# Attention phase: Vector-engine side work regrouped around the scores steps, FP4 weight pieces loaded one ahead, Pool's first-trip weight splits run further ahead of its slots

A Trainium2 kernel in raw Bass, reviewed for correctness before it was run.

## The reference

~~~python
import numpy as np
import jax
import jax.numpy as jnp
def _softmax(x, axis=-1):
    return jax.nn.softmax(x, axis=axis)
def _gelu(x):
    return jax.nn.gelu(x, approximate=True)
def _silu(x):
    return jax.nn.silu(x)
def _sigmoid(x):
    return jax.nn.sigmoid(x)
def _layernorm(x, axis=-1, eps=1e-05):
    m = jnp.mean(x, axis=axis, keepdims=True)
    v = jnp.var(x, axis=axis, keepdims=True)
    return (x - m) / jnp.sqrt(v + eps)
def _scatter_add(tgt, idx, src, axis=0):
    return tgt.at[idx].add(src)
def _segment_sum(src, seg, n):
    return jax.ops.segment_sum(src, seg, n)
kernel_name = 'mk_sandwich_d1_jaxref_r8_cf1b76'
def setup_inputs(seed: int=0):
    np.random.seed(seed)
    _w = jnp.asarray
    def _L0_attn_setup():
        import jax, jax.numpy as jnp
        import numpy as np
        BATCH, SEQ, D_MODEL, N_HEADS, D_HEAD = (2, 256, 256, 16, 128)
        ATTN_SCALE = np.sqrt(D_HEAD).astype(np.float32)
        IGNORE = jnp.float32(-100000.0)
        key = jax.random.key(seed)
        ks = jax.random.split(key, 5)
        init = 1.0 / np.sqrt(D_MODEL)
        return {'x': jax.random.normal(ks[0], (BATCH, SEQ, D_MODEL), jnp.float32), 'W_Q': jax.random.normal(ks[1], (N_HEADS, D_MODEL, D_HEAD), jnp.float32) * init, 'W_K': jax.random.normal(ks[2], (N_HEADS, D_MODEL, D_HEAD), jnp.float32) * init, 'W_V': jax.random.normal(ks[3], (N_HEADS, D_MODEL, D_HEAD), jnp.float32) * init, 'W_O': jax.random.normal(ks[4], (N_HEADS, D_HEAD, D_MODEL), jnp.float32) * init, 'b_Q': jnp.zeros((N_HEADS, D_HEAD), jnp.float32), 'b_K': jnp.zeros((N_HEADS, D_HEAD), jnp.float32), 'b_V': jnp.zeros((N_HEADS, D_HEAD), jnp.float32), 'b_O': jnp.zeros((D_MODEL,), jnp.float32)}
    _L0_attn_in = _L0_attn_setup()
    def _L0_ffn_setup():
        import jax, jax.numpy as jnp
        import numpy as np
        BLOCK_SIZE = 32
        HIDDEN_SIZE = 256
        MLP_DIM = 2048
        NVFP4_LUT = jnp.array([0.0, 0.5, 1.0, 1.5, 2.0, 3.0, 4.0, 6.0, 0.0, -0.5, -1.0, -1.5, -2.0, -3.0, -4.0, -6.0], dtype=jnp.float32)
        def dequant_nvfp4(W_packed, scales, block=BLOCK_SIZE):
            N = W_packed.shape[0]
            low = W_packed & 15
            high = W_packed >> 4 & 15
            idx = jnp.stack([low, high], axis=-1).reshape(N, -1)
            vals = NVFP4_LUT[idx]
            K = vals.shape[1]
            vals = vals.reshape(N, K // block, block) * scales[:, :, None]
            return vals.reshape(N, K)
        key = jax.random.key(seed)
        ks = jax.random.split(key, 7)
        x = jax.random.normal(ks[0], (4, 32, HIDDEN_SIZE), dtype=jnp.float32)
        gate_W_packed = jax.random.randint(ks[1], (MLP_DIM, HIDDEN_SIZE // 2), 0, 32, dtype=jnp.int32)
        gate_scales = jax.random.uniform(ks[2], (MLP_DIM, HIDDEN_SIZE // BLOCK_SIZE), dtype=jnp.float32) * 0.1 + 0.001
        up_W_packed = jax.random.randint(ks[3], (MLP_DIM, HIDDEN_SIZE // 2), 0, 32, dtype=jnp.int32)
        up_scales = jax.random.uniform(ks[4], (MLP_DIM, HIDDEN_SIZE // BLOCK_SIZE), dtype=jnp.float32) * 0.1 + 0.001
        down_W_packed = jax.random.randint(ks[5], (HIDDEN_SIZE, MLP_DIM // 2), 0, 32, dtype=jnp.int32)
        down_scales = jax.random.uniform(ks[6], (HIDDEN_SIZE, MLP_DIM // BLOCK_SIZE), dtype=jnp.float32) * 0.1 + 0.001
        return {'x': x, 'gate_W_packed': gate_W_packed, 'gate_scales': gate_scales, 'up_W_packed': up_W_packed, 'up_scales': up_scales, 'down_W_packed': down_W_packed, 'down_scales': down_scales}
    _L0_ffn_in = _L0_ffn_setup()
    _d = {'L0_attn_x': _L0_attn_in['x'], 'L0_attn_W_Q': _L0_attn_in['W_Q'], 'L0_attn_W_K': _L0_attn_in['W_K'], 'L0_attn_W_V': _L0_attn_in['W_V'], 'L0_attn_W_O': _L0_attn_in['W_O'], 'L0_attn_b_Q': _L0_attn_in['b_Q'], 'L0_attn_b_K': _L0_attn_in['b_K'], 'L0_attn_b_V': _L0_attn_in['b_V'], 'L0_attn_b_O': _L0_attn_in['b_O'], 'L0_ffn_gate_W_packed': _L0_ffn_in['gate_W_packed'], 'L0_ffn_gate_scales': _L0_ffn_in['gate_scales'], 'L0_ffn_up_W_packed': _L0_ffn_in['up_W_packed'], 'L0_ffn_up_scales': _L0_ffn_in['up_scales'], 'L0_ffn_down_W_packed': _L0_ffn_in['down_W_packed'], 'L0_ffn_down_scales': _L0_ffn_in['down_scales']}
    _x0 = _d['L0_attn_x']
    _d['L0_attn_x'] = jax.random.normal(jax.random.fold_in(jax.random.key(seed), 1), (16, 256, 256), dtype=_x0.dtype)
    del _x0
    return _d
def reference(L0_attn_x, L0_attn_W_Q, L0_attn_W_K, L0_attn_W_V, L0_attn_W_O, L0_attn_b_Q, L0_attn_b_K, L0_attn_b_V, L0_attn_b_O, L0_ffn_gate_W_packed, L0_ffn_gate_scales, L0_ffn_up_W_packed, L0_ffn_up_scales, L0_ffn_down_W_packed, L0_ffn_down_scales):
    def _L0_attn_ref(x, W_Q, W_K, W_V, W_O, b_Q, b_K, b_V, b_O):
        import jax, jax.numpy as jnp
        import numpy as np
        BATCH, SEQ, D_MODEL, N_HEADS, D_HEAD = (2, 256, 256, 16, 128)
        ATTN_SCALE = np.sqrt(D_HEAD).astype(np.float32)
        IGNORE = jnp.float32(-100000.0)
        q = jnp.einsum('bpd,hde->bphe', x, W_Q) + b_Q
        k = jnp.einsum('bpd,hde->bphe', x, W_K) + b_K
        v = jnp.einsum('bpd,hde->bphe', x, W_V) + b_V
        scores = jnp.einsum('bqhe,bkhe->bhqk', q, k) / ATTN_SCALE
        S = x.shape[1]
        causal = jnp.tril(jnp.ones((S, S), bool))
        scores = jnp.where(causal, scores, IGNORE)
        attn = jax.nn.softmax(scores, axis=-1)
        z = jnp.einsum('bkhe,bhqk->bqhe', v, attn)
        out = jnp.einsum('bqhe,hed->bqd', z, W_O) + b_O
        return out
    def _L0_ffn_ref(x, gate_W_packed, gate_scales, up_W_packed, up_scales, down_W_packed, down_scales):
        import jax, jax.numpy as jnp
        import numpy as np
        BLOCK_SIZE = 32
        HIDDEN_SIZE = 256
        MLP_DIM = 2048
        NVFP4_LUT = jnp.array([0.0, 0.5, 1.0, 1.5, 2.0, 3.0, 4.0, 6.0, 0.0, -0.5, -1.0, -1.5, -2.0, -3.0, -4.0, -6.0], dtype=jnp.float32)
        def dequant_nvfp4(W_packed, scales, block=BLOCK_SIZE):
            N = W_packed.shape[0]
            low = W_packed & 15
            high = W_packed >> 4 & 15
            idx = jnp.stack([low, high], axis=-1).reshape(N, -1)
            vals = NVFP4_LUT[idx]
            K = vals.shape[1]
            vals = vals.reshape(N, K // block, block) * scales[:, :, None]
            return vals.reshape(N, K)
        B, S, H = x.shape
        xt = x.reshape(B * S, H)
        Wg = dequant_nvfp4(gate_W_packed, gate_scales)
        Wu = dequant_nvfp4(up_W_packed, up_scales)
        Wd = dequant_nvfp4(down_W_packed, down_scales)
        gate = jnp.einsum('th,nh->tn', xt, Wg)
        up = jnp.einsum('th,nh->tn', xt, Wu)
        gelu = jnp.tanh(0.7978845608028654 * (gate + 0.044715 * gate ** 3)) * gate * 0.5 + gate * 0.5
        inter = gelu * up
        out = jnp.einsum('tn,hn->th', inter, Wd)
        return out.reshape(B, S, H)
    x = L0_attn_x
    x = x + _layernorm(_L0_attn_ref(_layernorm(x, axis=-1), L0_attn_W_Q, L0_attn_W_K, L0_attn_W_V, L0_attn_W_O, L0_attn_b_Q, L0_attn_b_K, L0_attn_b_V, L0_attn_b_O), axis=-1)
    x = x + _layernorm(_L0_ffn_ref(_layernorm(x, axis=-1), L0_ffn_gate_W_packed, L0_ffn_gate_scales, L0_ffn_up_W_packed, L0_ffn_up_scales, L0_ffn_down_W_packed, L0_ffn_down_scales), axis=-1)
    return x
_drawn_inputs = setup_inputs
def setup_inputs(seed=0):
    import zlib
    import numpy as np
    out = dict(_drawn_inputs(seed))
    spreads = {'L0_attn_b_Q': (0.0, 0.1),
     'L0_attn_b_K': (0.0, 0.1),
     'L0_attn_b_V': (0.0, 0.1),
     'L0_attn_b_O': (0.0, 0.1)}
    factors = {}
    for name, (base, spread) in spreads.items():
        noise = np.random.default_rng([zlib.crc32(name.encode()), seed]).standard_normal(out[name].shape)
        drawn = base * np.exp(spread * noise) if base else spread * noise
        out[name] = jnp.asarray(drawn.astype(out[name].dtype))
    for name, factor in factors.items():
        out[name] = (out[name] * factor).astype(out[name].dtype)
    return out
~~~

## The kernel before

This version passed the check below.

Parts that the change does not touch are left out, as marked.

~~~python
import concourse.bass as bass
from concourse import mybir
from contextlib import ExitStack
F32 = mybir.dt.float32
F32R = mybir.dt.float32r
I32 = mybir.dt.int32
F16 = mybir.dt.float16
ALU = mybir.AluOpType
ACT = mybir.ActivationFunctionType
P = 128
D = 256
KT = D // P
HEADS = 16
E = 128
SEQ = 256
CHUNK = 512
TT = CHUNK // P
TOKENS = 16 * SEQ
NCH = TOKENS // CHUNK
HG = 4
EPS = 1e-5
MASKED = -100000.0 * float(E) ** 0.5
SCALE = float(E) ** -0.5
MLP = 2048
NT = MLP // P
BLK = 32
PIECES = 3 * NT
PPS = PIECES // NCH
GELU_C = 0.7978845608028654
GELU_A = 0.044715
class Tally:
    def __init__(self, sem, value=0):
        self.sem, self.value = sem, value
    def add(self, ins, by=1):
        ins.then_inc(self.sem, by)
        self.value += by
        return self.value
PAIRS = [pair for h in range(0, HEADS, HG) for pair in (
# ... lines 39 to 41 left out
def attention_phase(nc, x_v, w_pairs, bq, bk, bv, bo, words_v, scales_v, x1_v, w4_v):
    with ExitStack() as ctx:
        def sb(name, shape, dt=F32):
            return ctx.enter_context(nc.sbuf_tensor(name, shape, dt))
        def sem(name):
            return ctx.enter_context(nc.semaphore(name))
# ... lines 48 to 50 left out
        RAW = 2
# ... lines 52 to 64 left out
        kT = [[sb(f"kT{i}_{s}", [P, CHUNK], F32R) for s in ("hi", "lo")] for i in range(2)]
        v = [sb(f"v_{s}", [P, TT, HG * E], F32R) for s in ("hi", "lo")]
        probs = [sb(f"probs{b}", [P, 384]) for b in range(2)]
        pT = [[sb(f"pT{b}_{s}", [P, 384], F32R) for s in ("hi", "lo")] for b in range(2)]
# ... lines 69 to 82 left out
        FB, UB = 3, 3
        fbank = [ctx.enter_context(nc.psum_tensor(f"fbank{i}", [P, 512], F32)) for i in range(FB)]
        ubank = [ctx.enter_context(nc.psum_tensor(f"ubank{i}", [P, 512], F32)) for i in range(UB)]
        obank = [ctx.enter_context(nc.psum_tensor(f"obank{i}", [P, 2, D], F32)) for i in range(2)]
# ... lines 87 to 96 left out
        s_xres = sem("x_res_loaded")
        s_res_used = sem("residual_added")
        s_stored = sem("x1_stored")
        s_var = sem("variance_ready")
# ... lines 101 to 116 left out
        s_dve_held = sem("dve_held")
        s_pool_held = sem("pool_held")
        s_dve = sem("dve_chain")
        def parts_of(pair):
            (kind, h), (other, _) = pair
            if kind == "q":
                return [p[:, h].rearrange("p m k e -> p m (k e)") for p in wqk_p]
            if kind == "v":
                return [p[:, h:h + 2].rearrange("p h k e -> p h (k e)") for p in wv_p]
            return [p[:, h:h + 2] for p in wo_p]
        def split_count(kind, h):
            return 1 + [(kind, h) in pair for pair in PAIRS].index(True)
        W4_SLOTS = [5, 6, 7, 10, 11, 13]
        X1_SLOTS = [0, 1, 2, 3, 4]
        NEXT_SLOTS = [8, 9, 10, 11]
        assert len(W4_SLOTS) == PPS
        FPC = 2 * HEADS + HEADS + (HEADS // HG) * TT + KT
        assert FPC % FB == 0
        UPC = 2 * HEADS
        FULL0 = KT + 2
        def step_plan(j):
            plan = [("q", j + 1), ("k", j + 1), ("pT", j)]
            if j == HEADS - 2:
                plan += [("xT", 0)]
            if j % HG == 0:
                plan += [("v", t) for t in range(TT)]
            if j > 0:
                plan += [("out", j - 1)]
            if j == HEADS - 2:
                plan += [("xT", 1)]
            if j < HEADS - 1:
                return plan + [("scores", j + 1), ("z", j)]
            return plan + [("z", j), ("scores", j + 1), ("out", j)]
        FULLS = ("q", "k", "v", "z", "xT")
        order = [(j, what) for j in range(HEADS) for what in step_plan(j)]
        place = {}
        for j, what in order:
            if what[0] in FULLS:
                group = j // HG if what[0] == "v" else 0
                place[what + (group,)] = len(place)
        assert len(place) == FPC
        def full_index(kind, n, group=0):
            return place[(kind, n, group)]
        block = ctx.enter_context(nc.Block())
        @block.sync
        def _(sp):
            sp.dma_start(x_in[:], x_v[:, 0:TT, :]).then_inc(s_x, 16)
            for n in range(len(PAIRS)):
                if n >= RAW:
                    sp.wait_ge(s_w_split, n - RAW + 1)
                sp.dma_start(raw[:, n % RAW], w_pairs[n]).then_inc(s_w[n % RAW], 16)
                if n == RAW - 1:
                    for dst, src in ((bias_q, bq), (bias_k, bk), (bias_v, bv)):
                        sp.dma_start(dst[:], src[:, :]).then_inc(s_bias, 16)
                    sp.dma_start(bias_o[:], bo.partition_broadcast(P)).then_inc(s_bias, 16)
                    sp.dma_start(x_res[:], x_v[:, 0:TT, :]).then_inc(s_xres, 16)
        @block.scalar
        def _(act):
            def split_hi(dst, bank, bias=None):
                if bias is None:
                    return act.activation(dst, bank, ACT.Copy)
                return act.activation(dst, bank, ACT.Identity, bias=bias)
            def full(n, dst, bank, bias=None):
                act.wait_ge(s_full, n + 1)
                split_hi(dst, bank, bias).then_inc(s_hi, 1)
# ... lines 182 to 184 left out
                act.activation(pr[:, 0:P], pr[:, 0:P], ACT.Exp, bias=nmax[i][b][:, 0:1],
                               scale=-1.0, accum_out=sums[i][b][:, 0:1])
                act.activation(pr[:, P:384], pr[:, P:384], ACT.Exp, bias=nmax[i][b][:, 1:2],
                               scale=-1.0, accum_out=sums[i][b][:, 1:2]).then_inc(s_exp, 1)
            for kt in range(KT):
                full(kt, xnT[0][:, kt, :], fbank[kt % FB][:])
            act.wait_ge(s_bias, 64)
            full(KT, qT[0][0][:], fbank[KT % FB][:], bias_q[:, 0:1])
            full(KT + 1, kT[0][0][:], fbank[(KT + 1) % FB][:], bias_k[:, 0:1])
            for b in range(2):
                exps(b, 0, b)
            def finish(c):
                act.wait_ge(s_res_used, c + 1)
                act.dma_start(x1_v[:, bass.ds(c * TT, TT), :], xn[:]).then_inc(s_stored, 16)
            def w4_store(n, k):
                act.wait_ge(s_w4_lo, n + 2)
                for part in range(2):
                    act.dma_start(w4_v[part][:, bass.ds(n, 1)],
                                  w4_p[k % 2][part][:].bitcast(F32).unsqueeze(1)).then_inc(s_w4_stored, 16)
            def w4_hi(n, k):
                act.wait_ge(s_w4, n + 1)
                act.wait_ge(s_w4_stored, n * 32 + 32)
                act.activation(w4_p[k % 2][0][:], w4[:], ACT.Copy).then_inc(s_w4_hi, 1)
            def w4_load(n):
                act.dma_start(words[:], words_v[:, bass.ds(n * P, P)]).then_inc(s_words, 16)
                act.dma_start(scale[:], scales_v[:, bass.ds(n * P, P)].unsqueeze(1).broadcast_to(
                    [P // 16, 16, P])).then_inc(s_words, 16)
            with act.Fori(0, NCH) as c:
                for j, what in order:
                    kind, m = what
                    if kind == "q" and j == 0:
                        act.wait_ge(s_xn, c + 1)
                        act.dma_start(x_in[:],
                                      x_v[:, bass.ds((c + 1) * TT, TT), :]).then_inc(s_x, 16)
                    if kind == "q" and j == 6:
                        finish(c)
                        act.dma_start(x_res[:],
                                      x_v[:, bass.ds(c * TT, TT), :]).then_inc(s_xres, 16)
                    if kind in FULLS:
                        i = full_index(kind, m, j // HG if kind == "v" else 0)
                        bank = fbank[(FULL0 + i) % FB][:]
                        n = c * FPC + (FULL0 + i)
                        h = m % HEADS
                        if kind == "q":
                            full(n, qT[h % 2][0][:], bank, bias_q[:, h:h + 1])
                        elif kind == "k":
                            full(n, kT[h % 2][0][:], bank, bias_k[:, h:h + 1])
                        elif kind == "v":
                            full(n, v[0][:, m, :], bank)
                        elif kind == "z":
                            full(n, zT[0][:], bank, bias_v[:, h:h + 1])
                        else:
                            full(n, xnT[0][:, m, :], bank)
                    elif kind == "pT":
                        for b in range(2):
                            u = 2 * m + b
                            act.wait_ge(s_pT, c * UPC + (u + 1))
                            split_hi(pT[b][0][:], ubank[u % UB][:, 0:384]).then_inc(s_pT_hi, 1)
                        for k, at in enumerate(W4_SLOTS):
                            if j == at + 2:
                                w4_store(c * PPS + k, k)
                        for k, at in enumerate(W4_SLOTS):
                            if j == at + 1:
                                w4_hi(c * PPS + k, k)
                        for k, at in enumerate(W4_SLOTS):
                            if j == at:
                                w4_load(c * PPS + k)
                    elif kind == "scores":
                        for b in range(2):
                            exps(c * UPC + (2 * m + b), m % 2, b)
            finish(NCH)
            act.wait_ge(s_stored, (NCH + 1) * 16)
            act.wait_ge(s_w4_stored, (PIECES + 2 - 1) * 32)
        @block.tensor
        def _(pe):
            def three(out, a, b, start, stop, skip=False):
                nc.tensor.matmul(out, a[0], b[0], start=start, stop=False, skip_group_check=skip)
                nc.tensor.matmul(out, a[0], b[1], start=False, stop=False, skip_group_check=skip)
                return nc.tensor.matmul(out, a[1], b[0], start=False, stop=stop,
                                        skip_group_check=skip)
            def bank_free(n):
# ... lines 266 to 272 left out
            def transpose_x(n, kt, bank):
                for t in range(TT):
                    last = nc.tensor.transpose(bank[:, t * P:(t + 1) * P],
                                               xn[:, t, kt * P:(kt + 1) * P], ident[:])
                last.then_inc(s_full, 1)
            def scores(i, b, bank):
# ... lines 279 to 301 left out
            with pe.Fori(0, NCH) as c:
                base = c * FPC
                for j, what in order:
                    kind, m = what
                    if kind in FULLS:
                        i = full_index(kind, m, j // HG if kind == "v" else 0)
                        bank = fbank[(FULL0 + i) % FB]
                        n = base + (FULL0 + i)
                    h = m % HEADS
                    if kind in ("q", "k"):
                        if kind == "q" and m < HEADS:
                            pe.wait_ge(s_w_split, split_count("k", m))
                        if kind == "q" and m == HEADS:
                            pe.wait_ge(s_lo, base + (FULL0 + full_index("xT", KT - 1) + 1))
                        project(n, bank[:], h, 0 if kind == "q" else 1)
                    elif kind == "xT":
                        bank_free(n)
# ... lines 319 to 321 left out
                    elif kind == "v":
                        if m == 0:
                            pe.wait_ge(s_w_split, split_count("v", j + HG - 1))
                        bank_free(n)
                        for kt in range(KT):
# ... lines 327 to 350 left out
                    elif kind == "z":
                        bank_free(n)
                        if m % HG == 0:
                            pe.wait_ge(s_lo, base + (FULL0 + full_index("v", TT - 1, m // HG) + 1))
                        e0 = (m % HG) * E
                        for b in range(2):
# ... lines 357 to 364 left out
                    elif kind == "out":
# ... lines 366 to 369 left out
                        for t in range(TT):
                            last = three(obank[t // 2][:, t % 2, :],
                                         [p[:, t * P:(t + 1) * P] for p in zT],
                                         [p[:, m, :] for p in wo_p],
                                         m == 0 and t % 2 == 0, m == HEADS - 1, skip=True)
                        if m == HEADS - 1:
                            last.then_inc(s_out, 1)
        @block.vector
        def _(dve):
            chain = Tally(s_dve)
            def after(ins, loop=None):
                chain.add(ins)
                dve.wait_ge(s_dve, chain.value if loop is None else loop + chain.value)
            def full(n, dst, hi, bank, bias=None):
                dve.wait_ge(s_hi, n + 1)
                if bias is None:
                    ins = dve.tensor_tensor(dst, bank, hi.bitcast(F32), ALU.subtract)
                else:
                    ins = dve.scalar_tensor_tensor(dst, bank, bias, hi.bitcast(F32),
                                                   ALU.add, ALU.subtract)
                ins.then_inc(s_lo, 1)
            def mask_scores(u, i, b, bank):
                dve.wait_ge(s_scores, u + 1)
                dve.sem_inc(s_dve_held, 1)
                for lo, hi, part in ((0, P, 0), (P, 384, 1)):
                    last = dve.tensor_tensor_reduce(
                        out=probs[b][:, lo:hi], in0=bank[:, lo:hi],
                        in1=mask[:, SEQ - (hi - lo):SEQ], scale=-SCALE, scalar=3.0e38,
                        op0=ALU.add, op1=ALU.min, accum_out=nmax[i][b][:, part:part + 1])
                last.then_inc(s_masked, 1)
            def invert_sums(u, i, b):
                dve.wait_ge(s_exp, u + 1)
                dve.reciprocal(rsum[i][b][:], sums[i][b][:]).then_inc(s_rsum, 1)
            def stats_of(src, t, loop):
                for i in (t, t + 1):
                    last = dve.bn_stats(stats[:, i, :], src[:, i, :])
                after(last, loop)
            def moments():
                dve.sem_inc(s_dve_held, 1)
                for t in range(TT):
                    last = dve.bn_aggr(mv[:, t, :], stats[:, t, :])
                last.then_inc(s_var, 1)
            def standardise(dst, src, t):
                for i in (t, t + 1):
                    last = dve.tensor_scalar(dst[:, i, :], src[:, i, :], mv[:, i, 0:1],
                                             rstd[:, i:i + 1], ALU.subtract, ALU.mult)
                return last
            def finish_x1(part, c, loop):
                if part in (0, 1):
                    stats_of(xn, 2 * part, loop)
                    if part == 1:
                        moments()
                elif part in (2, 3):
                    dve.wait_ge(s_rstd, c * 2 + 2)
                    after(standardise(xn, xn, 2 * (part - 2)), loop)
                elif part == 4:
                    dve.wait_ge(s_xres, c * 16 + 16)
                    dve.tensor_tensor(xn[:], xn[:], x_res[:], ALU.add).then_inc(s_res_used, 1)
            def norm_next_x(part, c, loop):
                if part in (0, 1):
                    dve.wait_ge(s_x, c * 16 + 32)
                    stats_of(x_in, 2 * part, loop)
                    if part == 1:
                        moments()
                elif part in (2, 3):
                    dve.wait_ge(s_rstd, c * 2 + 3)
                    dve.wait_ge(s_stored, c * 16 + 16)
                    last = standardise(xn, x_in, 2 * (part - 2))
                    if part == 3:
                        last.then_inc(s_xn, 1)
            def spread_codes(n, loop):
                dve.wait_ge(s_words, n * 32 + 32)
                after(dve.tensor_scalar(spread[:], words[:], 0xF0, 12, ALU.bitwise_and,
                                        ALU.logical_shift_left), loop)
                after(dve.scalar_tensor_tensor(spread[:], words[:], 0xF, spread[:],
                                               ALU.bitwise_and, ALU.bitwise_or), loop)
                dve.tensor_scalar(words[:], spread[:], 0x80008, 12, ALU.bitwise_and,
                                  ALU.logical_shift_left)
                after(dve.tensor_scalar(spread[:], spread[:], 0x70007, 9, ALU.bitwise_and,
                                        ALU.logical_shift_left), loop)
                after(dve.tensor_tensor(spread[:], spread[:], words[:], ALU.bitwise_or), loop)
            def dequantise(n):
                dve.wait_ge(s_w4_lo, n + 1)
                pair = spread[:].bitcast(F16).rearrange("p (w r) -> p r w", r=2)
                for r in range(2):
                    last = dve.scalar_tensor_tensor(w4[:, r, :], pair[:, r, :], 16384.0,
                                                    scale[:], ALU.mult, ALU.mult)
                last.then_inc(s_w4, 1)
            dve.memset(token[:, 0:1], 0.0).then_inc(s_out_used, 1)
            dve.wait_ge(s_x, 16)
            for t in (0, 2):
                stats_of(x_in, t, None)
            moments()
            dve.wait_ge(s_rstd, 1)
            for t in (0, 2):
                last = standardise(xn, x_in, t)
            last.then_inc(s_xn, 1)
            for kt in range(KT):
                full(kt, xnT[1][:, kt, :], xnT[0][:, kt, :], fbank[kt % FB][:])
            dve.wait_ge(s_bias, 64)
            full(KT, qT[0][1][:], qT[0][0][:], fbank[KT % FB][:], bias_q[:, 0:1])
# ... lines 471 to 474 left out
            for b in range(2):
                invert_sums(b, 0, b)
            per_step = 6 + 4 * PPS
            start = chain.value
            with dve.Fori(0, NCH) as c:
                base = c * FPC
                loop = c * per_step
                for j, what in order:
                    kind, m = what
                    h = m % HEADS
                    if kind in FULLS:
                        i = full_index(kind, m, j // HG if kind == "v" else 0)
                        bank = fbank[(FULL0 + i) % FB][:]
                        n = base + (FULL0 + i)
                        if kind == "q":
                            full(n, qT[h % 2][1][:], qT[h % 2][0][:], bank, bias_q[:, h:h + 1])
                        elif kind == "k":
                            full(n, kT[h % 2][1][:], kT[h % 2][0][:], bank, bias_k[:, h:h + 1])
                        elif kind == "v":
                            full(n, v[1][:, m, :], v[0][:, m, :], bank)
                        elif kind == "z":
                            full(n, zT[1][:], zT[0][:], bank, bias_v[:, h:h + 1])
                            if j in X1_SLOTS:
                                finish_x1(X1_SLOTS.index(j), c, loop)
                            elif j in NEXT_SLOTS:
                                norm_next_x(NEXT_SLOTS.index(j), c, loop)
                        else:
                            full(n, xnT[1][:, m, :], xnT[0][:, m, :], bank)
                    elif kind == "pT":
                        for b in range(2):
                            u = 2 * m + b
                            dve.wait_ge(s_pT_hi, c * UPC + (u + 1))
                            dve.tensor_tensor(pT[b][1][:], ubank[u % UB][:, 0:384],
                                              pT[b][0][:].bitcast(F32),
                                              ALU.subtract).then_inc(s_pT_lo, 1)
                        for k, at in enumerate(W4_SLOTS):
                            if j == at:
                                spread_codes(c * PPS + k, loop)
                    elif kind == "scores":
                        for b in range(2):
                            u = 2 * m + b
                            mask_scores(c * UPC + u, h % 2, b, ubank[(u % UPC) % UB])
                        for b in range(2):
                            invert_sums(c * UPC + (2 * m + b), h % 2, b)
                        if j in W4_SLOTS:
                            dequantise(c * PPS + W4_SLOTS.index(j))
                dve.wait_ge(s_out, c + 1)
                for i in range(2):
                    last = dve.tensor_tensor(xn[:, 2 * i:2 * i + 2, :], obank[i][:],
                                             bias_o[:].unsqueeze(1).broadcast_to([P, 2, D]),
                                             ALU.add)
                last.then_inc(s_out_used, 1)
                dve.wait_ge(s_out_used, c + 2)
            assert chain.value - start == per_step, (chain.value, start)
            for part in range(5):
                finish_x1(part, NCH, NCH * per_step - per_step)
        @block.gpsimd
        def _(pool):
            pool.memset(ident[:], 0.0).then_inc(s_pool, 1)
            pool.memset(mask[:], 0.0).then_inc(s_pool, 1)
            pool.memset(power[:], -0.5).then_inc(s_const, 1)
            pool.wait_ge(s_pool, 2)
            pool.affine_select(out=ident[:], in_=ident[:], compare_op=ALU.not_equal, fill=1.0,
                               base=0, pattern=[[-1, P]], channel_multiplier=1).then_inc(s_const, 1)
            pool.affine_select(out=mask[:, P:SEQ], in_=mask[:, P:SEQ], compare_op=ALU.is_ge,
                               fill=MASKED, base=0, pattern=[[-1, P]],
                               channel_multiplier=1).then_inc(s_const, 1)
            pool.wait_ge(s_const, 3)
            chain = Tally(s_pool, 2)
            def roots(count, loop):
                pool.wait_ge(s_var, count)
                pool.sem_inc(s_pool_held, 1)
                chain.add(pool.tensor_scalar(var_eps[:], mv[:, :, 1], EPS, 1.0, ALU.add, ALU.mult))
                pool.wait_ge(s_pool, chain.value if loop is None else loop + chain.value)
                pool.tensor_tensor(rstd[:], var_eps[:], power[:], ALU.pow).then_inc(s_rstd, 1)
            roots(1, None)
            def w4_lo(n, k):
                pool.wait_ge(s_w4_hi, n + 1)
# ... lines 553 to 555 left out
                pool.wait_ge(s_rsum, u + 1)
                pool.sem_inc(s_pool_held, 1)
                for lo, hi, part in ((0, P, 0), (P, 384, 1)):
                    last = pool.tensor_scalar(probs[b][:, lo:hi], probs[b][:, lo:hi],
                                              rsum[i][b][:, part:part + 1], 1.0,
                                              ALU.mult, ALU.mult)
                last.then_inc(s_probs, 1)
            def slot(c, j, loop):
                if j - 1 in W4_SLOTS:
                    w4_lo(c * PPS + W4_SLOTS.index(j - 1), W4_SLOTS.index(j - 1))
                for b in range(2):
                    normalise(c * UPC + (2 * (j + 1) + b), (j + 1) % 2, b)
                if j == X1_SLOTS[1]:
                    roots(c * 2 + 2, loop)
                if j == NEXT_SLOTS[1]:
                    roots(c * 2 + 3, loop)
            pool.memset(token[:, 0:1], 0.0).then_inc(s_w4_lo, 1)
            pool.memset(token[:, 1:2], 0.0).then_inc(s_w4_stored, 32)
            PPG = len(PAIRS) * HG // HEADS
            for n, pair in enumerate(PAIRS):
                pool.wait_ge(s_w[n % RAW], 16 * (n // RAW + 1))
                hi, lo = parts_of(pair)
                chain.add(pool.tensor_scalar(hi, raw[:, n % RAW], 1.0, 1.0, ALU.mult, ALU.mult))
                pool.wait_ge(s_pool, chain.value)
                last = pool.tensor_tensor(lo, raw[:, n % RAW], hi.bitcast(F32), ALU.subtract)
                last.then_inc(s_w_split, 1)
                if n == 0:
                    for b in range(2):
                        normalise(b, 0, b)
                elif n % PPG in (4, 5, 6):
                    slot(0, n // PPG * HG + n % PPG - 4, None)
                elif n % PPG == 0:
                    slot(0, n // PPG * HG - 1, None)
            slot(0, HEADS - 1, None)
            with pool.Fori(1, NCH) as c:
                for j in range(HEADS):
                    slot(c, j, (c - 1) * 2)
            roots(NCH * 2 + 2, (NCH - 2) * 2)
def mlp_phase(nc, x1_v, w4_v, out_v):
    with ExitStack() as ctx:
        def sb(name, shape, dt=F32):
            return ctx.enter_context(nc.sbuf_tensor(name, shape, dt))
        def sem(name):
            return ctx.enter_context(nc.semaphore(name))
        w4 = [sb(f"w4all_{s}", [P, PIECES, 2, P], F32R) for s in ("hi", "lo")]
        ident = sb("ident2", [P, P])
        power = sb("power2", [P, TT])
        x_in = sb("x1_in", [P, TT, D])
        x_res = sb("x1_res", [P, TT, D])
        xn = sb("x1n", [P, TT, D])
        y = sb("y", [P, TT, D])
        xnT = [sb(f"x1nT_{s}", [P, KT, CHUNK], F32R) for s in ("hi", "lo")]
# ... lines 608 to 616 left out
        gbank = [ctx.enter_context(nc.psum_tensor(f"gbank{i}", [P, 512], F32)) for i in range(3)]
        hbank = [ctx.enter_context(nc.psum_tensor(f"hbank{i}", [P, 512], F32)) for i in range(3)]
        obank = [ctx.enter_context(nc.psum_tensor(f"dbank{i}", [P, 2, D], F32)) for i in range(2)]
# ... lines 620 to 643 left out
        s_stored = sem("out_stored")
        def slot(j):
            return (j % NT) % 3
        def plan(j):
            if j == NT - 3:
                return [("gu", j + 2), ("xT", 0), ("down", j)]
            if j == NT - 2:
                return [("down", j), ("gu", j + 2)]
            return [("gu", j + 2), ("down", j)]
        order = [(j, what) for j in range(NT) for what in plan(j)]
        block = ctx.enter_context(nc.Block())
        @block.sync
        def _(sp):
            sp.dma_start(x_in[:], x1_v[:, 0:TT, :]).then_inc(s_x, 16)
            for q in range(NT // 2):
                for part in range(2):
                    sp.dma_start(w4[part][:, q * 6:q * 6 + 6].bitcast(F32), w4_v[part][:, q * 6:q * 6 + 6]
                                 ).then_inc(s_w4[q], 16)
            sp.dma_start(x_res[:], x1_v[:, 0:TT, :]).then_inc(s_xres, 16)
            def look_ahead(c):
                sp.wait_ge(s_xn, c + 1)
                if c is NCH - 1:
                    sp.dma_start(x_in[:], x1_v[:, 0:TT, :]).then_inc(s_x, 16)
                else:
                    sp.dma_start(x_in[:], x1_v[:, bass.ds((c + 1) * TT, TT), :]).then_inc(s_x, 16)
            def finish(c):
                sp.wait_ge(s_y, c + 1)
                sp.dma_start(out_v[:, bass.ds((c - 1) * TT, TT), :], y[:]).then_inc(s_stored, 16)
            def residual(c):
                sp.dma_start(x_res[:], x1_v[:, bass.ds(c * TT, TT), :]).then_inc(s_xres, 16)
            look_ahead(0)
            sp.wait_ge(s_y, 1)
# ... lines 676 to 686 left out
        def _(act):
# ... lines 688 to 691 left out
            def square(n, j):
                act.wait_ge(s_gu, n + 1)
                act.activation(sq[j % 2][:], gbank[slot(j)][:], ACT.Square).then_inc(s_sq, 1)
            def tanh(n, j):
                act.wait_ge(s_arg, n + 1)
# ... lines 697 to 724 left out
        def _(pe):
# ... lines 726 to 730 left out
            def transpose_x(count):
                pe.wait_ge(s_xn, count)
                for kt in range(KT):
# ... lines 734 to 737 left out
                    last.then_inc(s_xT, 1)
            def gate_up(j):
                i = j % NT
                if i % 2 == 0:
# ... lines 742 to 780 left out
        def _(dve):
            chain = Tally(s_dve)
            def after(ins, loop=None):
                chain.add(ins)
                dve.wait_ge(s_dve, chain.value if loop is None else loop + chain.value)
            def stats_of(src, t, loop):
                for i in (t, t + 1):
                    last = dve.bn_stats(stats[:, i, :], src[:, i, :])
                after(last, loop)
            def moments():
                dve.sem_inc(s_dve_held, 1)
                for t in range(TT):
                    last = dve.bn_aggr(mv[:, t, :], stats[:, t, :])
                last.then_inc(s_var, 1)
            def standardise(dst, src, t):
                for i in (t, t + 1):
                    last = dve.tensor_scalar(dst[:, i, :], src[:, i, :], mv[:, i, 0:1],
                                             rstd[:, i:i + 1], ALU.subtract, ALU.mult)
                return last
            def finish_y(part, c, loop):
# ... lines 801 to 808 left out
                else:
# ... lines 810 to 813 left out
                    if part == 5:
                        last.then_inc(s_y, 1)
            def norm_next_x(part, c, loop):
                if part in (0, 1):
                    dve.wait_ge(s_x, c * 16 + 32)
# ... lines 819 to 830 left out
            def argument(n, j):
                dve.wait_ge(s_sq, n + 1)
                dve.scalar_tensor_tensor(th[j % 2][:], sq[j % 2][:], 1.0 / GELU_A,
                                         gbank[slot(j)][:], ALU.add, ALU.mult).then_inc(s_arg, 1)
            def gated(n, j, loop):
                dve.wait_ge(s_tanh, n + 1)
                after(dve.scalar_tensor_tensor(act_v[j % 2][:], th[j % 2][:], 1.0,
                                               gbank[slot(j)][:], ALU.add, ALU.mult), loop)
                dve.scalar_tensor_tensor(act_v[j % 2][:], act_v[j % 2][:], 0.5,
                                         hbank[slot(j)][:], ALU.mult, ALU.mult).then_inc(s_inter, 1)
            dve.memset(y[:], 0.0).then_inc(s_down_used, 1)
            dve.wait_ge(s_x, 16)
# ... lines 843 to 856 left out
            with dve.Fori(0, NCH) as c:
                base = c * NT
                loop = c * per_step
                for j, (kind, m) in order:
# ... lines 861 to 863 left out
                    elif kind == "gu":
# ... lines 865 to 870 left out
                        elif 7 <= j < 11:
                            norm_next_x(j - 7, c, loop)
            assert chain.value - start == per_step
            for part in range(6):
                finish_y(part, NCH, NCH * per_step - per_step)
        @block.gpsimd
        def _(pool):
# ... lines 878 to 884 left out
            def roots(count, loop):
                pool.wait_ge(s_var, count)
                pool.sem_inc(s_pool_held, 1)
                chain.add(pool.tensor_scalar(var_eps[:], mv[:, :, 1], EPS, 1.0, ALU.add, ALU.mult))
                pool.wait_ge(s_pool, chain.value if loop is None else loop + chain.value)
                pool.tensor_tensor(rstd[:], var_eps[:], power[:], ALU.pow).then_inc(s_rstd, 1)
            def inter_lo(n, j):
                pool.wait_ge(s_iT_hi, n + 1)
                pool.tensor_tensor(iT[j % 4][1][:], act_v[j % 2][:], iT[j % 4][0][:].bitcast(F32),
                                   ALU.subtract).then_inc(s_iT_lo, 1)
            roots(1, None)
            inter_lo(0, 0)
            with pool.Fori(0, NCH) as c:
# ... lines 898 to 906 left out
def block_kernel(nc, x, w_pairs, bq, bk, bv, bo, words, scales, out):
    x_v = x.rearrange("b (t p) d -> p (b t) d", p=P)
    out_v = out.rearrange("b (t p) d -> p (b t) d", p=P)
    x1 = nc.dram_tensor("x1_scratch", (TOKENS + CHUNK, D), F32, kind="Internal").ap()
    x1_v = x1.rearrange("(t p) d -> p t d", p=P)
    w4_v = [nc.dram_tensor(f"w4_{s}_scratch", (P, PIECES, 2, P), F32, kind="Internal").ap()
            for s in ("hi", "lo")]
    attention_phase(nc, x_v, w_pairs, bq, bk, bv, bo, words, scales, x1_v, w4_v)
    mlp_phase(nc, x1_v[:, TT:, :], w4_v, out_v)
def kernel(**inputs):
    import numpy as _np
    import concourse.bacc as _bacc
    from concourse import mybir as _mybir
    from concourse.bass_utils import run_bass_kernel_spmd as _run
    nc = _bacc.Bacc("TRN2", target_bir_lowering=False, num_devices=1)
    given = {name.removeprefix("L0_"): _np.asarray(a) for name, a in inputs.items()}
    heads = {kind: given[f"attn_W_{kind.upper()}"] for kind in "qkvo"}
    for kind in "qkv":
        heads[kind] = heads[kind].reshape(HEADS, KT, P, E).transpose(0, 2, 1, 3)
    pairs = _np.stack([_np.stack([heads[kind][h].reshape(P, D) for kind, h in pair], axis=1)
                       for pair in PAIRS])
    q = NT // 2
    def columns(kind):
        gate, up = (given[f"ffn_{m}_{kind}"].reshape(q, P, 2, -1).transpose(3, 0, 2, 1)
                    for m in ("gate", "up"))
        down = given[f"ffn_down_{kind}"].reshape(2, P, q, -1).transpose(3, 2, 0, 1)
        gate_up = _np.stack([gate, up], axis=3).reshape(gate.shape[0], q, 4, P)
        return _np.concatenate([gate_up, down], axis=2).reshape(gate.shape[0], PIECES * P)
    laid = {
        "x": _np.concatenate([given["attn_x"], given["attn_x"][:CHUNK // SEQ]]),
        "w_pairs": pairs,
        "b_Q": given["attn_b_Q"].T, "b_K": given["attn_b_K"].T, "b_V": given["attn_b_V"].T,
        "b_O": given["attn_b_O"],
        "words": columns("W_packed"), "scales": columns("scales"),
    }
    arrays, aps = {}, []
    for name, a in laid.items():
        a = _np.ascontiguousarray(a)
        arrays[f"in_{name}"] = a
        aps.append(nc.dram_tensor(f"in_{name}", a.shape, _mybir.dt.from_np(a.dtype),
                                  kind="ExternalInput").ap())
    out = nc.dram_tensor("out_0", (16, SEQ, D), _mybir.dt.float32, kind="ExternalOutput").ap()
    block_kernel(nc, *aps, out)
    r = _run(nc, [arrays], core_ids=[0])
    return r.results[0]["out_0"]
~~~

## The change

The change spreads the Vector engine's side work (LayerNorm of the previous chunk, normalisation of the next, FP4 dequantisation) into smaller parts. A table, `extras`, places them after the masks, between the two reciprocals and after `z`. Each FP4 piece's words and scales are now fetched as soon as the preceding piece has been consumed, with one load before the loop and one padding piece at the end of the host arrays. In the first trip, Pool splits more weight pairs before it serves each slot, so that splitting stays ahead of the heads.

~~~diff
--- before.py
+++ after.py
@@ -125,11 +125,20 @@
                 return [p[:, h:h + 2].rearrange("p h k e -> p h (k e)") for p in wv_p]
             return [p[:, h:h + 2] for p in wo_p]
         def split_count(kind, h):
             return 1 + [(kind, h) in pair for pair in PAIRS].index(True)
-        W4_SLOTS = [5, 6, 7, 10, 11, 13]
-        X1_SLOTS = [0, 1, 2, 3, 4]
-        NEXT_SLOTS = [8, 9, 10, 11]
+        W4_SLOTS = [1, 3, 5, 7, 9, 11]
+        X1_ROOTS, NEXT_ROOTS = 2, 10
+        extras = {
+            (0, "sum"): ("x1", 0), (0, "z"): ("x1", 1), (2, "sum"): ("x1", 2),
+            (4, "sum"): ("x1", 3), (4, "z"): ("x1", 4), (6, "sum"): ("x1", 5), (6, "z"): ("x1", 6),
+            (8, "sum"): ("next", 0), (8, "z"): ("next", 1), (10, "sum"): ("next", 2),
+            (12, "sum"): ("next", 3), (12, "z"): ("next", 4),
+        }
+        for k, at in enumerate(W4_SLOTS):
+            extras[at, "masked"] = ("spread0", k)
+            extras[at, "sum"] = ("spread1", k)
+            extras[at, "z"] = ("scaled", k)
         assert len(W4_SLOTS) == PPS
         FPC = 2 * HEADS + HEADS + (HEADS // HG) * TT + KT
         assert FPC % FB == 0
         UPC = 2 * HEADS
@@ -193,9 +202,9 @@
             full(KT + 1, kT[0][0][:], fbank[(KT + 1) % FB][:], bias_k[:, 0:1])
             for b in range(2):
                 exps(b, 0, b)
             def finish(c):
-                act.wait_ge(s_res_used, c + 1)
+                act.wait_ge(s_res_used, c * 2 + 2)
                 act.dma_start(x1_v[:, bass.ds(c * TT, TT), :], xn[:]).then_inc(s_stored, 16)
             def w4_store(n, k):
                 act.wait_ge(s_w4_lo, n + 2)
                 for part in range(2):
@@ -208,16 +217,17 @@
             def w4_load(n):
                 act.dma_start(words[:], words_v[:, bass.ds(n * P, P)]).then_inc(s_words, 16)
                 act.dma_start(scale[:], scales_v[:, bass.ds(n * P, P)].unsqueeze(1).broadcast_to(
                     [P // 16, 16, P])).then_inc(s_words, 16)
+            w4_load(0)
             with act.Fori(0, NCH) as c:
                 for j, what in order:
                     kind, m = what
                     if kind == "q" and j == 0:
                         act.wait_ge(s_xn, c + 1)
                         act.dma_start(x_in[:],
                                       x_v[:, bass.ds((c + 1) * TT, TT), :]).then_inc(s_x, 16)
-                    if kind == "q" and j == 6:
+                    if kind == "q" and j == 7:
                         finish(c)
                         act.dma_start(x_res[:],
                                       x_v[:, bass.ds(c * TT, TT), :]).then_inc(s_xres, 16)
                     if kind in FULLS:
@@ -245,11 +255,9 @@
                                 w4_store(c * PPS + k, k)
                         for k, at in enumerate(W4_SLOTS):
                             if j == at + 1:
                                 w4_hi(c * PPS + k, k)
-                        for k, at in enumerate(W4_SLOTS):
-                            if j == at:
-                                w4_load(c * PPS + k)
+                                w4_load(c * PPS + (k + 1))
                     elif kind == "scores":
                         for b in range(2):
                             exps(c * UPC + (2 * m + b), m % 2, b)
             finish(NCH)
@@ -416,46 +424,61 @@
                 return last
             def finish_x1(part, c, loop):
                 if part in (0, 1):
                     stats_of(xn, 2 * part, loop)
-                    if part == 1:
-                        moments()
-                elif part in (2, 3):
+                elif part == 2:
+                    moments()
+                elif part in (3, 4):
                     dve.wait_ge(s_rstd, c * 2 + 2)
-                    after(standardise(xn, xn, 2 * (part - 2)), loop)
-                elif part == 4:
+                    after(standardise(xn, xn, 2 * (part - 3)), loop)
+                else:
+                    t = 2 * (part - 5)
                     dve.wait_ge(s_xres, c * 16 + 16)
-                    dve.tensor_tensor(xn[:], xn[:], x_res[:], ALU.add).then_inc(s_res_used, 1)
+                    dve.tensor_tensor(xn[:, t:t + 2, :], xn[:, t:t + 2, :], x_res[:, t:t + 2, :],
+                                      ALU.add).then_inc(s_res_used, 1)
             def norm_next_x(part, c, loop):
                 if part in (0, 1):
                     dve.wait_ge(s_x, c * 16 + 32)
                     stats_of(x_in, 2 * part, loop)
-                    if part == 1:
-                        moments()
-                elif part in (2, 3):
+                elif part == 2:
+                    moments()
+                elif part in (3, 4):
                     dve.wait_ge(s_rstd, c * 2 + 3)
                     dve.wait_ge(s_stored, c * 16 + 16)
-                    last = standardise(xn, x_in, 2 * (part - 2))
-                    if part == 3:
+                    last = standardise(xn, x_in, 2 * (part - 3))
+                    if part == 4:
                         last.then_inc(s_xn, 1)
-            def spread_codes(n, loop):
+            def spread0(n, loop):
                 dve.wait_ge(s_words, n * 32 + 32)
                 after(dve.tensor_scalar(spread[:], words[:], 0xF0, 12, ALU.bitwise_and,
                                         ALU.logical_shift_left), loop)
                 after(dve.scalar_tensor_tensor(spread[:], words[:], 0xF, spread[:],
                                                ALU.bitwise_and, ALU.bitwise_or), loop)
+            def spread1(loop):
                 dve.tensor_scalar(words[:], spread[:], 0x80008, 12, ALU.bitwise_and,
                                   ALU.logical_shift_left)
                 after(dve.tensor_scalar(spread[:], spread[:], 0x70007, 9, ALU.bitwise_and,
                                         ALU.logical_shift_left), loop)
                 after(dve.tensor_tensor(spread[:], spread[:], words[:], ALU.bitwise_or), loop)
-            def dequantise(n):
+            def scaled(n):
                 dve.wait_ge(s_w4_lo, n + 1)
                 pair = spread[:].bitcast(F16).rearrange("p (w r) -> p r w", r=2)
                 for r in range(2):
                     last = dve.scalar_tensor_tensor(w4[:, r, :], pair[:, r, :], 16384.0,
                                                     scale[:], ALU.mult, ALU.mult)
                 last.then_inc(s_w4, 1)
+            def extra(j, place, c, loop):
+                work, part = extras.get((j, place), (None, 0))
+                if work == "x1":
+                    finish_x1(part, c, loop)
+                elif work == "next":
+                    norm_next_x(part, c, loop)
+                elif work == "spread0":
+                    spread0(c * PPS + part, loop)
+                elif work == "spread1":
+                    spread1(loop)
+                elif work == "scaled":
+                    scaled(c * PPS + part)
             dve.memset(token[:, 0:1], 0.0).then_inc(s_out_used, 1)
             dve.wait_ge(s_x, 16)
             for t in (0, 2):
                 stats_of(x_in, t, None)
@@ -493,12 +516,9 @@
                         elif kind == "v":
                             full(n, v[1][:, m, :], v[0][:, m, :], bank)
                         elif kind == "z":
                             full(n, zT[1][:], zT[0][:], bank, bias_v[:, h:h + 1])
-                            if j in X1_SLOTS:
-                                finish_x1(X1_SLOTS.index(j), c, loop)
-                            elif j in NEXT_SLOTS:
-                                norm_next_x(NEXT_SLOTS.index(j), c, loop)
+                            extra(j, "z", c, loop)
                         else:
                             full(n, xnT[1][:, m, :], xnT[0][:, m, :], bank)
                     elif kind == "pT":
                         for b in range(2):
@@ -506,28 +526,26 @@
                             dve.wait_ge(s_pT_hi, c * UPC + (u + 1))
                             dve.tensor_tensor(pT[b][1][:], ubank[u % UB][:, 0:384],
                                               pT[b][0][:].bitcast(F32),
                                               ALU.subtract).then_inc(s_pT_lo, 1)
-                        for k, at in enumerate(W4_SLOTS):
-                            if j == at:
-                                spread_codes(c * PPS + k, loop)
                     elif kind == "scores":
                         for b in range(2):
                             u = 2 * m + b
                             mask_scores(c * UPC + u, h % 2, b, ubank[(u % UPC) % UB])
+                        extra(j, "masked", c, loop)
                         for b in range(2):
                             invert_sums(c * UPC + (2 * m + b), h % 2, b)
-                        if j in W4_SLOTS:
-                            dequantise(c * PPS + W4_SLOTS.index(j))
+                            if b == 0:
+                                extra(j, "sum", c, loop)
                 dve.wait_ge(s_out, c + 1)
                 for i in range(2):
                     last = dve.tensor_tensor(xn[:, 2 * i:2 * i + 2, :], obank[i][:],
                                              bias_o[:].unsqueeze(1).broadcast_to([P, 2, D]),
                                              ALU.add)
                 last.then_inc(s_out_used, 1)
                 dve.wait_ge(s_out_used, c + 2)
             assert chain.value - start == per_step, (chain.value, start)
-            for part in range(5):
+            for part in range(7):
                 finish_x1(part, NCH, NCH * per_step - per_step)
         @block.gpsimd
         def _(pool):
             pool.memset(ident[:], 0.0).then_inc(s_pool, 1)
@@ -564,30 +582,30 @@
                 if j - 1 in W4_SLOTS:
                     w4_lo(c * PPS + W4_SLOTS.index(j - 1), W4_SLOTS.index(j - 1))
                 for b in range(2):
                     normalise(c * UPC + (2 * (j + 1) + b), (j + 1) % 2, b)
-                if j == X1_SLOTS[1]:
+                if j == X1_ROOTS:
                     roots(c * 2 + 2, loop)
-                if j == NEXT_SLOTS[1]:
+                if j == NEXT_ROOTS:
                     roots(c * 2 + 3, loop)
             pool.memset(token[:, 0:1], 0.0).then_inc(s_w4_lo, 1)
             pool.memset(token[:, 1:2], 0.0).then_inc(s_w4_stored, 32)
-            PPG = len(PAIRS) * HG // HEADS
+            done = 0
             for n, pair in enumerate(PAIRS):
                 pool.wait_ge(s_w[n % RAW], 16 * (n // RAW + 1))
                 hi, lo = parts_of(pair)
                 chain.add(pool.tensor_scalar(hi, raw[:, n % RAW], 1.0, 1.0, ALU.mult, ALU.mult))
                 pool.wait_ge(s_pool, chain.value)
                 last = pool.tensor_tensor(lo, raw[:, n % RAW], hi.bitcast(F32), ALU.subtract)
                 last.then_inc(s_w_split, 1)
-                if n == 0:
+                if n == 4:
                     for b in range(2):
                         normalise(b, 0, b)
-                elif n % PPG in (4, 5, 6):
-                    slot(0, n // PPG * HG + n % PPG - 4, None)
-                elif n % PPG == 0:
-                    slot(0, n // PPG * HG - 1, None)
-            slot(0, HEADS - 1, None)
+                if n >= 8 and n % 2 == 0:
+                    slot(0, done, None)
+                    done += 1
+            for j in range(done, HEADS):
+                slot(0, j, None)
             with pool.Fori(1, NCH) as c:
                 for j in range(HEADS):
                     slot(c, j, (c - 1) * 2)
             roots(NCH * 2 + 2, (NCH - 2) * 2)
@@ -930,9 +948,10 @@
         gate, up = (given[f"ffn_{m}_{kind}"].reshape(q, P, 2, -1).transpose(3, 0, 2, 1)
                     for m in ("gate", "up"))
         down = given[f"ffn_down_{kind}"].reshape(2, P, q, -1).transpose(3, 2, 0, 1)
         gate_up = _np.stack([gate, up], axis=3).reshape(gate.shape[0], q, 4, P)
-        return _np.concatenate([gate_up, down], axis=2).reshape(gate.shape[0], PIECES * P)
+        pieces = _np.concatenate([gate_up, down], axis=2).reshape(gate.shape[0], PIECES * P)
+        return _np.concatenate([pieces, pieces[:, :P]], axis=1)
     laid = {
         "x": _np.concatenate([given["attn_x"], given["attn_x"][:CHUNK // SEQ]]),
         "w_pairs": pairs,
         "b_Q": given["attn_b_Q"].T, "b_K": given["attn_b_K"].T, "b_V": given["attn_b_V"].T,
~~~

## The check

The check is the build for the chip, then a run in the instruction-level simulator with its race detector on. The run must end, and the outputs must be finite and agree with the reference within bounds. The ways it can end:

A. it passes
B. a data race: two accesses to the same memory (SBUF, PSUM or DRAM) that nothing orders, a PSUM bank conflict among them
C. a semaphore race: a wait that different increments can meet, or an increment or clear that is not ordered with a wait and can change what the wait sees
D. deadlock or hang: instructions wait on each other for ever, whether the build finds the cycle, the simulator stops, or the run times out
E. NaN or inf turns up in an output or on the way
F. wrong values: finite, but they differ from the reference by more than the check allows
G. a read of memory that was never written or still holds another tile's data, or an access out of bounds
H. the build refuses the kernel: no space, an operand or instruction that the hardware rules do not allow, or a check of the builder such as low-precision accumulation
I. the chip stops the program with an error

## The review, before the run

**Words and scales.** `w4_load(0)` runs before the loop, and `w4_load(c * PPS + (k + 1))` follows `w4_hi(n)`, which waits `s_w4 >= n + 1`. That increment sits on the last instruction of `scaled(n)`. It comes after both `spread0` and `spread1`, whose final write is waited through `after`. So the DMA cannot overwrite `words` or `scale` while they are in use. `s_words` reaches 32(n+1) only after load n, because load n+1 is issued after piece n is consumed. The hi-then-load adjacency already existed at j = 6, 7 and 11.

**Padding piece.** The highest index is 7·6+6 = 48, which needs 49·128 = 6272 columns. The host appends `pieces[:, :P]`, so the access is in bounds for both arrays.

**w4 pipeline.** With slots 1, 3, …, 11:
- `scaled` is at step `at`, `w4_hi` and `w4_lo` at `at+1`, and the store at `at+2`, at most 13.
- `scaled(n)` waits `s_w4_lo >= n+1`, which for k >= 1 is Pool's lo of n-1 at slot `at-1`.
- `w4_hi(n)` waits `s_w4_stored >= 32n+32`, and store n-1 was issued earlier on the same queue.
- The final count is 32 + 48·32 = 49·32, which matches the closing wait.

No cycle is found.

**LayerNorm counts.**
- `s_var` and `s_rstd` start at 1. The x1 moments at (2, "sum") give 2c+2, and the next-x moments at (10, "sum") give 2c+3. Pool serves them in slots 2 and 10, and the Vector engine consumes them at steps 4 and 12.
- `s_res_used` now rises by two per chunk (parts 5 and 6), against `c * 2 + 2`. The tail runs `range(7)`, so `finish(NCH)` gets its 18.
- `finish(c)` moved to Scalar's step 7, after the add at (6, "z"). The Vector engine overwrites `xn` at step 12 after `s_stored >= 16c+16`.
- `x_res` is reloaded only after the add. Its nine loads match the final wait of 144.

**Vector chain.** There are two x1 stats, two x1 standardises, two next stats and 6·4 spread steps. That is 30 = `6 + 4 * PPS`, so the assertion holds and the tail offset is right. The `extras` keys do not collide: norm work uses even steps and FP4 work odd ones.

**Pool, first trip.** Slot j formerly ran after 8g+5+r splits, or 8g+9 for r = 3 (j = 4g+r), except slot 15, which ran after all 32. It now runs after 9+2j = 8g+9+2r, never fewer. Apart from the waits that stand ahead of them in Pool's order, splits depend only on SP loads, which wait on `s_w_split`. Slots 0 to 11 are served at n = 8 to 30, and the last four slots follow the loop. The `s_pool` chain stands at 37 before `Fori`. The last wait is 12+40 = 52, against 37+14+1 = 52.

**Reused buffers.** `stats`, `mv` and `rstd` are rewritten only after an `s_rstd` round trip, or by later instructions in the same order as before. `spread` for n+1 is written after `s_words`, which implies `s_w4`. `rsum` stays ordered through `s_pT_hi`. PSUM traffic keeps its former guards.

**Numerics.** The arithmetic is unchanged and only its placement moves; the residual add is split in halves `t:t+2`.

**Least trusted place.** Load 48, at step 12 of the last trip, is never waited on. Scalar ends with waits on `s_stored` and `s_w4_stored` only. The Trainium skill's DMA page says completion is not FIFO per issuing engine. Nothing in the attention phase touches `words` or `scale` afterwards. By size, attention fills about 200 KiB per partition, and the left-out declarations appear to put these tiles near its end. The MLP tiles need about 150 KiB, so an overlap is unlikely. The remaining risk is the release of `s_words`: a clear or reuse of that semaphore would not be ordered after its last 32 increments. A closing `act.wait_ge(s_words, (PIECES + 1) * 32)` would remove the doubt.

Chances: A 62%, B 9%, C 15%, D 5%, E 1%, F 3%, G 2%, H 2%, I 1%.

Forecast: A

## The result

The version failed with a semaphore race.

~~~text
SemaphoreRace: The program ends on core 0 but no engine of the core is ordered after these semaphore increments. Wait for each on core 0 before the program ends (a plain Pool drain also waits for Pool's own DMAs):
  semaphore $104 words_loaded: Activation (I-673) (incremented it to 1568)
~~~

## The repair

A later version passed the same check. Against the failing version:

~~~diff
--- before.py
+++ after.py
@@ -257,18 +257,19 @@
                             if j == at + 1:
                                 w4_hi(c * PPS + k, k)
                                 w4_load(c * PPS + (k + 1))
                     elif kind == "scores":
                         for b in range(2):
                             exps(c * UPC + (2 * m + b), m % 2, b)
             finish(NCH)
             act.wait_ge(s_stored, (NCH + 1) * 16)
             act.wait_ge(s_w4_stored, (PIECES + 2 - 1) * 32)
+            act.wait_ge(s_words, (PIECES + 1) * 32)
         @block.tensor
         def _(pe):
             def three(out, a, b, start, stop, skip=False):
                 nc.tensor.matmul(out, a[0], b[0], start=start, stop=False, skip_group_check=skip)
                 nc.tensor.matmul(out, a[0], b[1], start=False, stop=False, skip_group_check=skip)
                 return nc.tensor.matmul(out, a[1], b[0], start=False, stop=stop,
                                         skip_group_check=skip)
             def bank_free(n):
                 pe.wait_ge(s_lo, n - FB + 1)
~~~

## Why

**The fault.** The change moved each FP4 load one piece ahead, and the last load then has no consumer.

`w4_load(0)` runs before the loop. Inside it, `w4_load(c * PPS + (k + 1))` follows `w4_hi(c * PPS + k, k)` whenever `j == at + 1`. Each `w4_load` starts two DMAs, and each ends in `.then_inc(s_words, 16)`, so one load adds 32.

**The count.**
- `NCH` is 8 and `PPS` is 6, so the loop issues 48 loads. With the one before the loop there are 49, numbered 0 to 48.
- The final value of `s_words` is 49 · 32 = 1568, the number in the tool's message.
- The only wait on `s_words` in the printed lines is in `spread0`: `dve.wait_ge(s_words, n * 32 + 32)`. Its largest `n` is 7 · 6 + 5 = 47, so the largest value waited for is 48 · 32 = 1536.
- The last 32 increments, from 1536 to 1568, are waited on by nobody.

Load 48 is issued when `c` is 7 and `k` is 5. `W4_SLOTS[5]` is 11, so this is step 12 of the last trip. Scalar then finishes the trip, runs `finish(NCH)` and waits on `s_stored` and `s_w4_stored`. Neither wait counts load 48's increments. The tool therefore reports that "no engine of the core is ordered after these semaphore increments" and names `words_loaded`, incremented by Activation.

**Why the version before passed.** It had the load `w4_load(c * PPS + k)` with `k` from 0 to 5. That made 48 loads and a final value of 1536, which is what `spread_codes` waited for at `n` = 47. Increments and waits ended level.

The other look-ahead load in this loop does not leak. The `x_in` load for chunk `c + 1` is consumed in the same trip by `dve.wait_ge(s_x, c * 16 + 32)`. At `c` = 7 that is 144, equal to the nine loads of 16.

**The repair.** It adds one line: `act.wait_ge(s_words, (PIECES + 1) * 32)`. `PIECES` is 48, so the wait is for 1568, exactly the final value. Because it is the full count, both DMAs of load 48 have landed before Scalar leaves its part of the attention phase. That is a real ordering, so the line cures the fault and does more than silence the check. It does not remove the cause of the extra work: load 48 still fetches data that nothing uses. Leaving that load out of the last trip would also level the counts (not run).

**What has nothing to do with it.** The repair changes no other line and the later version passed. So the `extras` table, the split LayerNorm parts, `s_res_used` at two per chunk, the moved `finish(c)`, Pool's slot order and the `roots` placement play no part. The appended `pieces[:, :P]` on the host only keeps load 48 in bounds.

**Not settled.** The message gives one instruction, I-673, and does not say which of the two DMAs in `w4_load` it is. It also does not say whether the memory or semaphore is used again by `mlp_phase`. The declarations that would show that are left out.

## On a chip

Harm on a chip is not shown. The Trainium skill's DMA page says that DMAs from one issuing engine need not complete in order. The work that follows the load in the code makes a late landing improbable, and no chip run is shown.

## The review in hindsight

The review named the cause and chose another letter. It wrote "Load 48, at step 12 of the last trip, is never waited on", and the closing wait it proposed is, word for word, the line the repair adds. It still forecast A at 62% and gave C 15%.

The step that went wrong is the weighing: "Nothing in the attention phase touches `words` or `scale` afterwards", followed by an estimate of tile sizes and "an overlap is unlikely". This treated the unwaited load mainly as a question of whether memory would collide. The review did name the semaphore side, a clear or reuse of `s_words` not ordered after its last 32 increments, but gave it too little weight. The size estimate also rested on declarations that are left out, so it could not close the doubt.

Two things in the code pointed the other way. The counts did not match: 49 loads raise `s_words` to 1568, while the largest wait in `spread0` is 1536; before the change both were 1536. And Scalar already ends with `act.wait_ge(s_stored, (NCH + 1) * 16)` and `act.wait_ge(s_w4_stored, (PIECES + 2 - 1) * 32)`, so the kernel already drained Scalar's stores before leaving the phase.

The review compared waits with increments for `s_words` piece by piece, but did not set the final value against the largest wait until its last doubt. The passing version contradicts none of its other counts, though "9+2j" splits before slot j holds only for the first twelve slots; the last four run after all 32.

## What to carry to other kernels

When a load is moved one trip or one piece ahead, compute the final value of its semaphore and compare it with the largest value any engine waits for. A prefetch issued on the last trip that no engine waits for, even a harmless one from padding, should get a closing wait (for Pool's own DMAs a plain Pool drain also serves) or be left out. The simulator rejects DMA increments that no engine is ordered after when the program ends, even where, as here, the kernel never reads the data. Do not rely on later DMAs from the same engine to stand in for that wait; here they did not.
